# A change to a kernel

A Trainium2 kernel in raw Bass. Each change is traced through the code before it is run; then its result is given, and at the end why.

## The inputs

From the reference program:

~~~python
kernel_name = 'mk_conv_attn_hybrid_d4_conv_nchw128_r2_2c6f0f'
~~~

The reference program's inputs, by name, type and shape:

~~~text
x: float32 [8, 64, 32, 32]
L0_conv_w_theta: float32 [32, 64]
L0_conv_w_phi: float32 [32, 64]
L0_conv_w_g: float32 [32, 64]
L0_conv_w_last: float32 [64, 32]
L1_conv_w_d: float32 [64, 64, 9]
L1_conv_b_d: float32 [64]
L1_conv_w_u: float32 [64, 64, 9]
L1_conv_b_u: float32 [64]
L1_conv_w_r: float32 [64, 64, 9]
L1_conv_b_r: float32 [64]
L1_conv_w_l: float32 [64, 64, 9]
L1_conv_b_l: float32 [64]
L2_attn_Wq: float32 [512, 64]
L2_attn_Wk: float32 [512, 64]
L2_attn_Wv: float32 [512, 64]
L2_attn_Wu: float32 [64, 512]
L2_attn_bu: float32 [64]
L2_ffn_sigma: float32 [16]
L2_ffn_phi: float32 [2048, 16]
L2_ffn_M_u: float32 [4, 3, 64, 64]
L2_ffn_M_phi_plus: float32 [4, 16, 64, 64]
L2_ffn_M_phi_minus: float32 [4, 16, 64, 64]
L2_ffn_log_weights: float32 [4]
L2_ffn_gumbel: float32 [4]
L3_attn_Wq: float32 [64, 64]
L3_attn_bq: float32 [64]
L3_attn_Wk: float32 [64, 64]
L3_attn_bk: float32 [64]
L3_attn_Wv: float32 [64, 64]
L3_attn_bv: float32 [64]
L3_attn_Wo: float32 [64, 64]
L3_attn_bo: float32 [64]
L3_ffn_gate_w: float32 [32, 64]
L3_ffn_gate_b: float32 [32]
L3_ffn_weight1: float32 [32, 65, 256]
L3_ffn_weight2: float32 [32, 257, 64]
~~~

## The kernel

This version passes the check below. Parts that the changes do not touch are left out, as marked.

~~~python
import numpy as np
from contextlib import ExitStack
import concourse.bass as bass
from concourse import mybir
from concourse.alu_op_type import AluOpType as ALU
F32 = mybir.dt.float32
BF16 = mybir.dt.bfloat16
F16 = mybir.dt.float16
ACT = mybir.ActivationFunctionType
AX = mybir.AxisListType
ds = bass.ds
B, C, H, W = 8, 64, 32, 32
T = H * W
P = 2 * C
G = B // 2
HALF = (slice(0, C), slice(C, P))
BANK = 512
# ... lines 18 to 26 left out
    def sb(name, shape, dt=F32):
        return ctx.enter_context(nc.sbuf_tensor(name, shape, dt))
# ... lines 29 to 33 left out
def setup_stage(nc, m, ins):
    WARM = 24
    with ExitStack() as ctx:
        sb, pb, sem = open_pools(nc, ctx)
        w_in, ident_ok, zeroed, const_ok, warm = sem("w_in"), sem("ident_ok"), sem("pads_zeroed"), sem("const_ok"), sem("warmed")
        warm_ps = pb("warm_ps", [P, P])
        with nc.Block() as block:
# ... lines 41 to 55 left out
            def _(pe):
                pe.wait_ge(ident_ok, 1)
                for n in range(WARM):
                    mm = nc.tensor.matmul(warm_ps[:, :], m.ident[:, :], m.ident[:, :], start=True, stop=True)
                mm.then_inc(warm, 1)
            @block.gpsimd
            def _(pool):
                nc.gpsimd.memset(m.ident[:, :], 0.0).then_inc(zeroed, 1)
                nc.gpsimd.memset(m.average[:, :], 0.0).then_inc(zeroed, 1)
                pool.wait_ge(zeroed, 2)
                nc.gpsimd.affine_select(out=m.ident[:, :], in_=m.ident[:, :], compare_op=ALU.not_equal, fill=1.0,
# ... lines 67 to 71 left out
            def _(dve):
# ... lines 73 to 77 left out
                nc.vector.tensor_tensor(m.centre[:, :], m.ident[:, :], m.average[:, :], ALU.subtract)
                nc.vector.tensor_copy(m.ident_bf[:, :], m.ident[:, :])
CB = C // 2
QUAD = 4
NQ = B // QUAD
def nonlocal_stage(nc, m, extra):
# ... lines 84 to 89 left out
    with ExitStack() as ctx:
        sb, pb, sem = open_pools(nc, ctx)
# ... lines 92 to 120 left out
        def rows_of(im):
            return slice(im * CB, (im + 1) * CB)
# ... lines 123 to 127 left out
        with nc.Block() as block:
# ... lines 129 to 152 left out
            def _(pe):
                for p in range(2):
                    mm = nc.tensor.matmul(ps[2][HALF[p], 0:3 * CB], m.w_proj[:, :], m.ident[0:3 * CB, 0:3 * CB], start=True, stop=True)
                mm.then_inc(wt_ok, 1)
                for im in range(QUAD):
                    mm = nc.tensor.matmul(ps[3][rows_of(im), 0:C], m.w_last[:, :], m.ident[0:C, 0:C], start=True, stop=True)
# ... lines 159 to 170 left out
                def values():
                    pe.wait_ge(q_act, 3)
                    pe.wait_ge(q_dve, 5)
                    for half in range(2):
                        for g in (2 * half, 2 * half + 1):
                            for k in range(NB):
                                mm = nc.tensor.matmul(ps[2 + half][:, (g % 2) * BANK + k * C:(g % 2) * BANK + (k + 1) * C], m.x[:, g, k * P:(k + 1) * P],
# ... lines 178 to 201 left out
                def score_t(u):
                    q, c, k = u // (NH * NB), u // NB % NH, u % NB
                    out = [ring[(2 * u + im // 2) % 3][:, (im % 2) * BANK:(im % 2 + 1) * BANK] for im in range(QUAD)]
                    def shifted(pair, start):
                        for im in (2 * pair, 2 * pair + 1):
                            some = slice(im * CB, im * CB + 3)
                            mm = nc.tensor.matmul(out[im], ones[some, :], shift_t[q][some, c * BANK:(c + 1) * BANK], start=start, stop=not start)
# ... lines 209 to 251 left out
                def turn_scale(w):
# ... lines 253 to 255 left out
                    for k in range(NB // NH):
                        mm = nc.tensor.matmul(o_ps[:, k * P:(k + 1) * P], wide[:, q, c * NB // NH + k, :, :].rearrange("p i c -> p (i c)"), m.ident[:, :],
# ... lines 258 to 315 left out
            def _(dve):
# ... lines 317 to 338 left out
                def scale(q):
# ... lines 340 to 342 left out
                    nc.vector.tensor_copy(wide[:, q, :, :, :].rearrange("p k i c -> p (k i) c"),
                                          inv.rearrange("p k i -> p (k i)").to_broadcast([P, NB * QUAD, CB])).then_inc(wide_ok, 1)
# ... lines 345 to 404 left out
def conv_passes(nc, m, lines, first, tag, extra, beside=None):
    LINES = H
    FWD, BWD = LINES - 1, LINES - 2
    with ExitStack() as ctx:
        sb, pb, sem = open_pools(nc, ctx)
# ... lines 410 to 423 left out
        with nc.Block() as block:
            @block.tensor
            def _(pe):
                if beside is not None:
                    beside.tensor_first(pe)
                for n in range(1, FWD + BWD + 1):
# ... lines 430 to 438 left out
                    nc.tensor.matmul(conv[odd], m.ident[:, :], added[n % AHEAD][:, :, :], start=True, stop=False)
# ... lines 440 to 568 left out
def layernorm_stage(nc, m, out_piece, tag, extra=None, by_token=None):
# ... lines 570 to 572 left out
    with ExitStack() as ctx:
        sb, pb, sem = open_pools(nc, ctx)
# ... lines 575 to 583 left out
        with nc.Block() as block:
            @block.tensor
            def _(pe):
# ... lines 587 to 595 left out
                for u in range(N):
# ... lines 597 to 601 left out
                    for j in range(TP):
                        mm = nc.tensor.transpose(back[u % 2][:, j * P:(j + 1) * P], scaled_piece(u)[:, 2 * j:2 * j + 2, :].rearrange("p a c -> p (a c)"), m.ident[:, :])
# ... lines 604 to 619 left out
            def _(dve):
                for u in range(N + 1):
# ... lines 622 to 624 left out
                    if u:
# ... lines 626 to 630 left out
                        nc.vector.tensor_tensor(scaled_piece(u - 1), centred[(u - 1) % (AHEAD + 1)][:, :, :],
                                                inv[:, u - 1, :].to_broadcast([P, 2 * TP, C]), ALU.mult).then_inc(scaled_ok, 1)
# ... lines 633 to 636 left out
WINDOW = 32
CHUNK = 128
SUB = 16
NW = CHUNK // SUB
KEYS = WINDOW + SUB
# ... lines 642 to 645 left out
PER_UNIT = BANK // CHUNK
EARLY = 6
def swap_copies(nc, m, pool, units, done, ready=None):
# ... lines 649 to 656 left out
    for u in units:
        if ready is not None:
            pool.wait_ge(ready, u + 1)
        some = slice(u * PER_UNIT, (u + 1) * PER_UNIT)
        for p in range(2):
            link(nc.gpsimd.tensor_copy(m.swapped[HALF[1 - p], some, WINDOW:PIECE], m.pieces[HALF[p], some, WINDOW:PIECE]))
# ... lines 663 to 681 left out
def window_attention_stage(nc, m, phi_rows):
    NT = 2 * 2 * NW // 2
    LAST = CHUNKS - 1
    SECOND = EARLY * PER_UNIT
    LONG = C + KEYS
    RING = 3
    with ExitStack() as ctx:
        sb, pb, sem = open_pools(nc, ctx)
        queries = sb("queries", [P, 2, NW, HP, SUB])
        xt = [sb(f"win_xt{k}", [P, 4, P]) for k in range(RING)]
        before = sb("win_before", [WINDOW, P])
        shifted = sb("shifted", [P, NT, KEYS])
        probs = sb("win_probs", [P, NT, C])
        probs_t = sb("win_probs_t", [P, 2, 2, 2, P])
        heads_t = sb("win_heads_t", [P, 2, 2, 4, HP, SUB])
        rmax, rsum, rinv = (sb(n, [P, NT]) for n in ("win_max", "win_sum", "win_inv"))
        q_ps = pb("q_ps", [P, 2, HP, CHUNK])
        s_ps = pb("s_ps", [P, 2, BANK])
        t_ps = pb("t_ps", [P, 2, 2, 2, P])
        z_ps = pb("z_ps", [P, 2, 2, 4, HP, SUB])
        o_ps = z_ps[:, 0, 0, 0:2, :, :].rearrange("p j h n -> p (j h n)")
        scored = s_ps[:, :, 0:NW * KEYS].rearrange("p r (v n) -> p r v n", n=KEYS)
        (padded, q_ok, q_act, q_dve, s_ok, cleared, sub_ok, p_ok, pt_ok, pt_act, pt_dve, z_ok, max_ok, sum_ok, inv_ok, n_ok,
         zt_c, o_ok, o_c) = (sem("w_" + n) for n in (
             "padded", "queries", "queries_act", "queries_dve", "scores", "before_cleared", "shifted", "probs", "probs_turned", "pt_act", "pt_dve",
             "heads", "max", "sum", "inv", "normed", "heads_taken", "out", "added"))
        xt_in = [sem(f"w_xt_in{k}") for k in range(RING)]
        MOVES = 6
        def image(p, half):
            return m.pieces if p == half else m.swapped
        def loops(i, d=0):
            return 0 <= i + d <= LAST
        def corners(row):
            return row.rearrange("p (v t k) -> p v t k", t=KEYS // SUB, k=SUB)[:, :, 0::2, :]
        with nc.Block() as block:
            @block.sync
            def _(sp):
                sp.wait_ge(cleared, 1)
                for i in range(CHUNKS):
                    if i in TABLES_AT:
                        hankel_load(m, phi_rows, sp, TABLES_AT.index(i))
                    if i >= RING:
                        sp.wait_ge(z_ok, i - RING + 1)
                    for t in range(4):
                        old = max(WINDOW - t * SUB, 0)
                        if old:
                            src = m.normed[CHUNK - old:CHUNK, i - 1, :] if i % PER_PAIR else before[0:old, :]
                            sp.dma_start(xt[i % RING][0:old, t, :], src).then_inc(xt_in[i % RING], 16)
                        first = t * SUB + old - WINDOW
                        sp.dma_start(xt[i % RING][old:LONG, t, :], m.normed[first:first + LONG - old, i, :]).then_inc(xt_in[i % RING], 16)
            @block.gpsimd
            def _(pool):
                nc.gpsimd.memset(before[:, :], 0.0).then_inc(cleared, 1)
                nc.gpsimd.memset(probs[:, :, KEYS:C], 0.0).then_inc(padded, 1)
                for i in range(CHUNKS):
                    if i == 1:
                        pool.wait_ge(n_ok, 1)
                        swap_copies(nc, m, pool, range(EARLY, 2 * G), m.swapped_early)
                    pool.wait_ge(inv_ok, i + 1)
                    whole = probs[:, :, 0:KEYS]
                    nc.gpsimd.tensor_tensor(whole, whole, rinv[:, :].to_broadcast([P, NT, KEYS]), ALU.mult).then_inc(n_ok, 1)
            @block.tensor
            def _(pe):
                def query(i):
                    if i:
                        pe.wait_ge(q_dve, i)
                        pe.wait_ge(q_act, i)
                    for n in range(HP):
                        for p in range(2):
                            mm = nc.tensor.matmul(q_ps[:, p, n, :], m.win_qk[HALF[p], n, :], m.pieces[HALF[p], i, WINDOW:PIECE], start=True, stop=True)
                    mm.then_inc(q_ok, 1)
                def scores(i):
                    if i == SECOND:
                        pe.wait_ge(m.swap_ok, m.swapped_early + 6)
                    pe.wait_ge(q_act, i + 1)
# ... lines 757 to 764 stand in the diff
                                for c in range(2):
                                    for r in range(2):
                                        j = 4 * high + 2 * jj + c
                                        mm = nc.tensor.matmul(scored[HALF[c], r, 4 * p + 2 * jj + high, :], queries[HALF[r], p, j, :, :].rearrange("p h n -> p (h n)"),
                                                              image(p, r)[HALF[r], i, j * SUB:j * SUB + KEYS], start=False, stop=True, skip_group_check=True)
                    mm.then_inc(s_ok, 1)
                def turn_probs(i):
                    pe.wait_ge(n_ok, i + 1)
                    if i:
                        pe.wait_ge(pt_act, i)
                        pe.wait_ge(pt_dve, i)
                    else:
                        pe.wait_ge(padded, 1)
                    for r in range(2):
                        for p in range(2):
                            for jj in range(2):
                                v = 8 * r + 4 * p + 2 * jj
                                mm = nc.tensor.transpose(t_ps[:, r, p, jj, :], probs[:, v:v + 2, :].rearrange("p a n -> p (a n)"), m.ident[:, :])
                    mm.then_inc(pt_ok, 1)
                def output(i):
                    pe.wait_ge(zt_c, i + 1)
                    for n in range(HP):
                        for p in range(2):
                            mm = nc.tensor.matmul(o_ps[HALF[p], :], m.win_vo[:, n, :], heads_t[:, :, p, :, n, :],
                                                  start=(n == 0), stop=(n == HP - 1), skip_group_check=True)
                    mm.then_inc(o_ok, 1)
                def attend(i):
                    pe.wait_ge(pt_act, i + 1)
                    pe.wait_ge(pt_dve, i + 1)
                    pe.wait_ge(xt_in[i % RING], 16 * MOVES * (i // RING + 1))
                    if i:
                        pe.wait_ge(o_c, i)
                    for p in range(2):
                        for t in range(4):
                            for high in range(2):
                                rows = slice(high * C, high * C + KEYS)
                                for r in range(2):
                                    mm = nc.tensor.matmul(z_ps[HALF[r], high, p, t, :, :].rearrange("p h n -> p (h n)"), xt[i % RING][rows, t, p * C:(p + 1) * C],
                                                          probs_t[rows, r, p, t // 2, (t % 2) * C:(t % 2 + 1) * C], start=True, stop=True)
                    mm.then_inc(z_ok, 1)
                def body(i):
                    if loops(i, 1):
                        scores(i + 1)
                    if loops(i, -1):
                        output(i - 1)
                    turn_probs(i)
                    if loops(i, 2):
                        query(i + 2)
                    attend(i)
                query(0)
                scores(0)
                query(1)
                for i in range(CHUNKS):
                    body(i)
                output(LAST)
            @block.scalar
            def _(act):
                def take_queries(i):
# ... lines 823 to 825 left out
                    nc.scalar.activation(queries[:, 0, :, :, :], q_ps[:, 0, :, :].rearrange("p h (j n) -> p j h n", j=NW), ACT.Copy).then_inc(q_act, 1)
                def exps(i):
# ... lines 828 to 830 left out
                    nc.scalar.activation(probs[:, :, 0:KEYS], shifted[:, :, :], ACT.Exp).then_inc(p_ok, 1)
# ... lines 832 to 853 left out
            def _(dve):
                def take_queries(i):
# ... lines 856 to 858 left out
                    nc.vector.tensor_copy(queries[:, 1, :, :, :], q_ps[:, 1, :, :].rearrange("p h (j n) -> p j h n", j=NW)).then_inc(q_dve, 1)
# ... lines 860 to 862 left out
                def shift(i):
# ... lines 864 to 866 left out
                    for r in range(2):
                        some = slice(r * NT // 2, (r + 1) * NT // 2)
                        nc.vector.tensor_tensor(shifted[:, some, :], scored[:, r, :, :], rmax[:, some].to_broadcast([P, NT // 2, KEYS]), ALU.subtract).then_inc(sub_ok, 1)
                def sums(i):
# ... lines 871 to 873 left out
                    nc.vector.tensor_reduce(rsum[:, :], probs[:, :, 0:KEYS], axis=AX.X, op=ALU.add).then_inc(sum_ok, 1)
# ... lines 875 to 879 left out
                def add(i):
                    dve.wait_ge(o_ok, i + 1)
                    x = m.x_flat[:, i * CHUNK:(i + 1) * CHUNK]
                    nc.vector.scalar_tensor_tensor(out=x, in0=o_ps, scalar=m.win_bias[:, 0:1], in1=x, op0=ALU.add, op1=ALU.add).then_inc(o_c, 1)
# ... lines 884 to 903 left out
FILTERS = 16
SCALES = 4
# ... lines 906 to 925 left out
def spectral_stage(nc, m, phi_rows):
    KP = FILTERS // 2
    SETS = SPANS + 1
    PARTS = ((0, 1), (2, 3), (4,))
    TURN_AT = (2, 4, 6)
    UNITS = G * KP * 2
    with ExitStack() as ctx:
        sb, pb, sem = open_pools(nc, ctx)
# ... lines 934 to 953 left out
        def out_of(lo, cnt, par):
            half, first = lo // (T // 2), lo % (T // 2) // 2
            return o_ps[HALF[par], half, :, first:first + cnt // 2]
# ... lines 957 to 960 left out
        def tokens(g, piece, part):
            some = PARTS[part]
            return ut[g % 2][:, piece, :, some[0]:some[-1] + 1, :, :]
# ... lines 964 to 971 left out
        with nc.Block() as block:
            @block.sync
            def _(sp):
                for g in range(G):
                    for part in range(2):
                        sp.wait_ge(ut_c, len(PARTS) * g + part + 1)
                        some = slice(PARTS[part][0], PARTS[part][-1] + 1)
                        for half in range(2):
                            for piece in range(PIECES16):
                                sp.dma_start(late[g % 2][HALF[half], piece, :, some, :, :], ut[g % 2][HALF[1], piece, :, some, :, :]).then_inc(late_in[g % 2], 16)
# ... lines 982 to 1012 left out
            def _(pe):
                def turn(g, part):
# ... lines 1015 to 1017 left out
                    for n, s in enumerate(PARTS[part]):
                        for par in range(2):
                            src = u if s < SPANS else du
                            first = (SPAN * (SPANS - 1 - s) if s < SPANS else 0) + 1 - par
                            mm = nc.tensor.transpose(turned(g, part)[:, :, n, par, :], src[:, first:first + SPAN - 1:2], m.ident[:, :])
                    mm.then_inc(ut_ok, 1)
                def product(out, g, j, b, s, table, lo, first, last):
                    for n, (hu, hf) in enumerate(PRODUCTS):
                        for a in range(2):
                            mm = nc.tensor.matmul(out[HALF[a], :, :], ut[g % 2][:, hu, b, s, a, :],
                                                  table[:, hf, 2 * j:2 * j + 2, lo + 1 - a:lo + 1 - a + SPAN],
                                                  start=first and n == 0, stop=last and n == len(PRODUCTS) - 1, skip_group_check=True)
                    return mm
                def first_block(out, g, j, b, s, opens):
                    some = slice(2 * j, 2 * j + 2)
                    if b == 0 and j == 0 and s == 0:
                        pe.wait_ge(late_in[g % 2], 128 * (g // 2 + 1))
                    for piece in range(PIECES16):
                        for a in range(2):
                            nc.tensor.matmul(out[HALF[a], :, 0:P + a], late[g % 2][:, piece, b, s, a, :],
                                             m.hankel[:, 0, some, 1 - a:CORNER], start=opens and piece == 0, stop=piece == 1, skip_group_check=True)
                    for n, (hu, hf) in enumerate(PRODUCTS):
                        for a in range(2):
                            mm = nc.tensor.matmul(out[HALF[a], :, P + a:SPAN], ut[g % 2][:, hu, b, s, a, :],
                                                  m.hankel[:, hf, some, CORNER:CORNER + P - a], start=False, stop=n == len(PRODUCTS) - 1, skip_group_check=True)
# ... lines 1043 to 1076 left out
                def autoregressive(g):
# ... lines 1078 to 1083 left out
                    for late in range(2):
                        for seg, (lo, cnt) in enumerate(SEGMENTS):
                            for par in range(2):
                                first = (0 if late else AR - 1) + lo + par
                                bank = (lo // (T // 2), par)
                                mm = nc.tensor.matmul(out_of(lo, cnt, par), ar[:, SCALES - 1 - seg, late, :],
                                                      apart[:, :, first:first + cnt - 1:2], start=bank not in opened, stop=False, skip_group_check=True)
                                opened.add(bank)
                    mm.then_inc(ar_ok, 1)
                def mix(g, j, some):
                    for n in range(2):
                        for seg in some:
                            lo, cnt = SEGMENTS[seg]
                            for table, sums in ((m.mix_hi, sums_hi), (m.mix_lo, sums_hi), (m.mix_hi, sums_lo)):
                                for par in range(2):
                                    mm = nc.tensor.matmul(out_of(lo, cnt, par), table[:, 2 * j + n, SCALES - 1 - seg, par, :],
                                                          sums[:, n, :, par, lo // 2:(lo + cnt) // 2], start=False, stop=False, skip_group_check=True)
# ... lines 1101 to 1191 left out
def linear_attention_stage(nc, m, ins):
# ... lines 1193 to 1196 left out
    with ExitStack() as ctx:
        sb, pb, sem = open_pools(nc, ctx)
# ... lines 1199 to 1207 left out
        s_ps = [pb(f"lin_sps{k}", [P, BANK]) for k in range(2)]
# ... lines 1209 to 1213 left out
        with nc.Block() as block:
# ... lines 1215 to 1218 left out
            def _(pe):
# ... lines 1220 to 1225 left out
                def sum_up(u):
# ... lines 1227 to 1230 left out
                    for t in range(HT4):
                        mm = nc.tensor.matmul(s_ps[g % 2][:, 0:P + 1], kv[u % 2][:, t, 0:P], kv[u % 2][:, t, P:2 * P + 1],
# ... lines 1233 to 1248 left out
                for g in range(G):
                    pe.wait_ge(pq_ok, g + 1)
                    pe.wait_ge(s_c, G)
                    for half in HALVES:
                        if g and half == 0:
                            pe.wait_ge(o_c, 2 * g)
                        for t in range(HT4):
                            tile = half * HT4 + t
                            mm = nc.tensor.matmul(big[half][:, t, 0:P + NH], q_e[g % 2][:, tile * P:(tile + 1) * P], sums[:, g, :], start=True, stop=True)
# ... lines 1258 to 1260 left out
                    for n, half in enumerate(HALVES):
# ... lines 1262 to 1264 left out
                        for t in range(HT4):
                            mm = nc.tensor.transpose(s_ps[half][:, t * P:(t + 1) * P], heads[:, half * HT4 + t, :], m.ident[:, :])
# ... lines 1267 to 1279 left out
            def _(act):
# ... lines 1281 to 1294 left out
                for g in range(G):
                    if g + 1 < G:
                        exp_queries(g + 1)
                    for n, half in enumerate(HALVES):
# ... lines 1299 to 1301 left out
                        nc.scalar.copy(heads_t[:, half * BANK:(half + 1) * BANK], s_ps[half][:, :]).then_inc(t_c, 1)
# ... lines 1303 to 1305 left out
            def _(dve):
                def take_keys(u):
# ... lines 1308 to 1310 left out
                    nc.vector.tensor_tensor(kv[u % 2][:, :, 0:2 * P], big[u % 2][:, :, :],
                                            m.lin_rows[:, :, :].rearrange("p a (b c) -> p b (a c)", b=1).to_broadcast([P, HT4, 2 * P]), ALU.add).then_inc(kv_c, 1)
# ... lines 1313 to 1316 left out
                def mask(g):
                    dve.wait_ge(s_ok, 2 * g + 2)
                    nc.vector.tensor_tensor(sums[:, g, 0:P], s_ps[g % 2][:, 0:P], m.lin_mask[:, :], ALU.mult).then_inc(ksum, 1)
                    nc.vector.tensor_scalar(sums[:, g, P:P + NH], m.lin_mask[:, ::HEAD_DIM], s_ps[g % 2][:, P:P + 1], None, ALU.mult).then_inc(s_c, 1)
# ... lines 1321 to 1325 left out
                for u in range(UNITS):
# ... lines 1327 to 1329 left out
                    if u and u % 2 == 0:
                        mask(u // 2 - 1)
                phi_queries(0)
                mask(G - 1)
                for g in range(G):
                    for n, half in enumerate(HALVES):
                        part = inv[:, half * HT4:(half + 1) * HT4, :]
                        dve.wait_ge(v_ok, 2 * g + n + 1)
                        nc.vector.tensor_scalar(part, big[half][:, :, P:P + NH], m.eps[:, 0:1], None, ALU.add).then_inc(d_ok, 1)
# ... lines 1339 to 1343 left out
                        nc.vector.tensor_tensor(heads[:, half * HT4:(half + 1) * HT4, :].rearrange("p t (h d) -> p t h d", d=HEAD_DIM),
                                                big[half][:, :, 0:P].rearrange("p t (h d) -> p t h d", d=HEAD_DIM),
                                                part.to_broadcast([P, HT4, NH, HEAD_DIM]), ALU.mult).then_inc(h_ok, 1)
# ... lines 1347 to 1361 left out
def expert_stage(nc, m, ins, out):
    with ExitStack() as ctx:
        sb, pb, sem = open_pools(nc, ctx)
# ... lines 1365 to 1392 left out
        with nc.Block() as block:
# ... lines 1394 to 1408 left out
            def _(pe):
                for p in range(2):
                    mm = nc.tensor.transpose(a_ps[0:C, p * EXPERTS:(p + 1) * EXPERTS], (m.gate, m.ex_b2)[p][:, :], m.ident[0:EXPERTS, 0:EXPERTS])
                mm.then_inc(g_t, 1)
                for n in range(G * 2):
                    g, half = n // 2, n % 2
# ... lines 1415 to 1423 left out
                    for t in range(4):
                        mm = nc.tensor.transpose(t_ps[n % 2][:, t * P:(t + 1) * P], m.normed[:, g * 8 + half * 4 + t, :], m.ident[:, :])
                    mm.then_inc(x_t, 1)
                pe.wait_ge(x_c, 2 * G)
                for q in range(QUADS):
                    pe.wait_ge(keep_ok, q + 1)
                    for half in range(2):
                        if q:
                            pe.wait_ge(k_c, half + 1)
                        for t in range(4):
                            tile = half * 4 + t
                            mm = nc.tensor.transpose(t_ps[half][:, t * P:(t + 1) * P], kept[q][:, tile * P:(tile + 1) * P], m.ident[:, :])
# ... lines 1436 to 1443 left out
                for q in range(GROUPS):
                    for e in range(STRIPS):
                        mm = nc.tensor.matmul(h_ps[q // 4][e * STRIP:(e + 1) * STRIP, q % 4, :], pooled[:, q * STRIPS + e, :], m.ex_w1[:, q * STRIPS + e, :],
                                              start=True, stop=True, skip_group_check=True)
                    if q % 4 == 3:
                        mm.then_inc(h_ok, 1)
                for n in range(GROUPS // 2):
# ... lines 1451 to 1453 left out
                    for k in range(4):
                        mm = nc.tensor.transpose(t_ps[n % 2][:, k * P:(k + 1) * P], hidden[:, 2 * n + k // 2, (k % 2) * P:(k % 2 + 1) * P], m.ident[:, :])
                    mm.then_inc(ht_ok, 1)
                pe.wait_ge(ht_c, GROUPS // 2)
                for e in range(0, EXPERTS, 2):
                    for t in range(HT):
                        for p in range(2):
                            mm = nc.tensor.matmul(b_ps[HALF[p], e // 2 * B:(e // 2 + 1) * B], m.ex_w2[:, e + p, t, :],
                                                  hidden_t[:, (e + p) // STRIPS, t, (e + p) % STRIPS, :], start=(t == 0), stop=(t == HT - 1), skip_group_check=True)
                mm.then_inc(m_ok, 1)
                pe.wait_ge(m_c, 2)
                for q in range(QUADS):
                    mm = nc.tensor.transpose(a_ps[:, q * C:(q + 1) * C], made[:, 4 * q:4 * q + 4, :].rearrange("c b e -> c (b e)"), m.ident[0:C, 0:C])
# ... lines 1467 to 1476 left out
            def _(act):
# ... lines 1478 to 1481 left out
                for n in range(2 * G):
                    g, half = n // 2, n % 2
# ... lines 1484 to 1486 left out
                    nc.scalar.copy(xt[:, g, half * 4:half * 4 + 4, :], t_ps[n % 2][:, :].rearrange("p (t c) -> p t c", c=P)).then_inc(x_c, 1)
                for q in range(QUADS):
                    for half in range(2):
                        act.wait_ge(k_t, 2 * q + half + 1)
                        nc.scalar.copy(kept_t[q][:, half * 4:half * 4 + 4, :], t_ps[half][:, :].rearrange("p (t c) -> p t c", c=P)).then_inc(k_c, 1)
# ... lines 1492 to 1497 left out
                for b in range(B):
                    if b % 4 >= 2:
                        rows = slice((b % 4) * EXPERTS, (b % 4 + 1) * EXPERTS)
                        nc.scalar.copy(spread[rows, b // 2, (b % 2) * C:(b % 2 + 1) * C], a_ps[rows, (b // 4) * C:(b // 4 + 1) * C]).then_inc(s_ca, 1)
            @block.vector
            def _(dve):
# ... lines 1504 to 1539 left out
                for p in range(2):
                    nc.vector.tensor_tensor(made[:, :, p::2].rearrange("c b e -> c e b"), b_ps[HALF[p], 0:B * EXPERTS // 2].rearrange("c (e b) -> c e b", b=B),
                                            b2_t[:, p::2].to_broadcast([C, EXPERTS // 2, B]), ALU.add).then_inc(m_c, 1)
                dve.wait_ge(s_t, 1)
                for b in range(B):
                    if b % 4 < 2:
                        rows = slice((b % 4) * EXPERTS, (b % 4 + 1) * EXPERTS)
# ... lines 1547 to 1562 left out
    sb, pb, sem = open_pools(nc, ctx)
# ... lines 1564 to 1571 left out
def weight_loads(m, raw, ins, sp):
# ... lines 1573 to 1576 left out
    def row(name, n):
        return ins[name].rearrange("(a c) -> a c", a=1).to_broadcast([P, n])
# ... lines 1579 to 1589 left out
    for p in range(2):
        cols = slice(p * C, (p + 1) * C)
        load(m.win_bias[HALF[p], 0:1], column("L2_attn_bu"))
# ... lines 1593 to 1608 left out
class LateWeights:
    def __init__(self, nc, m, raw, phi_rows, ctx):
        sb, pb, sem = open_pools(nc, ctx)
# ... lines 1612 to 1614 left out
        self.mask = sb("win_mask", [SUB, KEYS])
# ... lines 1616 to 1625 left out
        (self.edges, self.pad_ok, self.turned_ok, self.taken, self.phi_ok, self.t_ok, self.t_c, self.qk_ok, self.qk_c, self.vo_ok, self.sig_ok,
         self.row_ok, self.exp_ok, self.step, self.pstep, self.diag_ok, self.gain_ok, self.mk, self.rows_out, self.pick_ok) = (sem("ws_" + n) for n in (
# ... lines 1628 to 1639 left out
    def turn_taps(self, n, some):
        for s in some:
            for po in range(2):
                first = 2 * s - po + 1
                mm = self.nc.tensor.transpose(self.turned[:, s, po, :], self.padded[:, n, first:first + 2, :].rearrange("o t i -> o (t i)"), self.m.ident[0:C, 0:C])
# ... lines 1645 to 1655 left out
    def tensor(self, pe, n):
        nc, m, raw = self.nc, self.m, self.raw
        if n in (1, 2):
            for k in range(4 * (n - 1), 4 * n):
                mm = nc.tensor.transpose(self.phi_ps[:, k * P:(k + 1) * P], raw.phi[:, k, :], m.ident[:, :])
            if n == 2:
                mm.then_inc(self.phi_ok, 1)
        if n in (3, 4):
            for h in range(4 * (n - 3), 4 * (n - 2)):
                mm = nc.tensor.transpose(self.wut_ps[0:C, h, :], raw.wu[:, h * C:(h + 1) * C], m.ident[0:C, 0:C])
# ... lines 1666 to 1729 left out
    def vector(self, dve, n):
# ... lines 1731 to 1750 left out
        if n == 6:
            dve.wait_ge(self.pstep, 5)
            nc.vector.tensor_scalar(self.phi_n[:, :], self.phi_ps[:, :], size[:, 2:3], None, ALU.mult).then_inc(self.pstep, 1)
        if n == 7:
            dve.wait_ge(self.pstep, 6)
            nc.vector.tensor_copy(self.phi_t[:, 0, SPAN:SPAN + NEAR], self.phi_n[:, 0:NEAR]).then_inc(self.row_ok, 1)
        if n == 8:
            dve.wait_ge(self.row_ok, 2)
            nc.vector.tensor_tensor(self.phi_t[:, 1, SPAN:SPAN + NEAR], self.phi_n[:, 0:NEAR], self.phi_t[:, 0, SPAN:SPAN + NEAR], ALU.subtract).then_inc(self.row_ok, 1)
        if n == 9:
            dve.wait_ge(self.sig_ok, 2)
            nc.vector.tensor_tensor(size[:, 3:4], size[:, 0:1], raw.sigma[:, 0:1], ALU.mult).then_inc(self.pstep, 1)
            dve.wait_ge(self.pstep, 7)
            nc.vector.tensor_scalar(self.diag[:, :], m.ident[0:FILTERS, 0:FILTERS], size[:, 3:4], None, ALU.mult).then_inc(self.diag_ok, 1)
        if n == 10:
            dve.wait_ge(self.t_ok, 1)
            nc.vector.tensor_copy(self.wut[:, :, :], self.wut_ps[0:C, :, :]).then_inc(self.t_c, 1)
        if n == 11:
            dve.wait_ge(self.qk_ok, 1)
            nc.vector.tensor_scalar(m.win_qk[:, :, :].rearrange("p n c -> p (n c)"), self.qk_ps[:, :, :].rearrange("p h c -> p (h c)"), C ** -0.5, None, ALU.mult).then_inc(self.qk_c, 1)
        if n == 12:
            dve.wait_ge(self.exp_ok, 1)
            nc.vector.reciprocal(col[:, 2:3], col[:, 1:2]).then_inc(self.step, 1)
            dve.wait_ge(self.step, 3)
            nc.vector.tensor_scalar(m.soft[:, :], m.soft[:, :], col[:, 2:3], None, ALU.mult).then_inc(self.step, 1)
            dve.wait_ge(self.step, 4)
            nc.vector.tensor_reduce(m.best[:, :], m.soft[:, :], axis=AX.X, op=ALU.max).then_inc(self.pick_ok, 1)
        if n in (17, 18):
            r = n - 17
            dve.wait_ge(self.vo_ok, 1)
            nc.vector.tensor_copy(m.win_vo[HALF[r], :, :], self.vo_ps[HALF[r], r::2, :])
        if n == 15:
            dve.wait_ge(self.gain_ok, 1)
            nc.vector.tensor_copy(m.gain[:, :], self.gain_ps[:, 0, 0:FILTERS]).then_inc(self.pick_ok, 1)
    def stores(self, block):
        @block.sync
        def _(sp):
            sp.wait_ge(self.row_ok, 3)
            sp.dma_start(self.phi_rows[:, :, 0:SPAN + NEAR], self.phi_t[:, :, 0:SPAN + NEAR]).then_inc(self.rows_out, 16)
            sp.wait_ge(self.both_ok, 3)
            sp.dma_start(self.phi_rows[:, :, SPAN + NEAR:PHI_ROW], self.phi_t[:, :, SPAN + NEAR:PHI_ROW]).then_inc(self.rows_out, 16)
            sp.wait_ge(self.rows_out, 32)
    def masks(self, pool):
        nc, m, mask, mk = self.nc, self.m, self.mask, self.mk
        blocks = m.lin_mask[:, :].rearrange("p (h d) -> p h d", d=HEAD_DIM)
        nc.gpsimd.memset(m.lin_mask[:, :], 1.0).then_inc(mk, 1)
        nc.gpsimd.memset(mask[:, :], 0.0).then_inc(mk, 1)
        pool.wait_ge(mk, 2)
        nc.gpsimd.affine_select(out=blocks, in_=blocks, compare_op=ALU.is_ge, fill=0.0, base=0,
                                pattern=[[-HEAD_DIM, P // HEAD_DIM], [0, HEAD_DIM]], channel_multiplier=1).then_inc(mk, 1)
        pool.wait_ge(mk, 3)
        nc.gpsimd.affine_select(out=blocks, in_=blocks, compare_op=ALU.is_ge, fill=0.0, base=HEAD_DIM - 1,
                                pattern=[[HEAD_DIM, P // HEAD_DIM], [0, HEAD_DIM]], channel_multiplier=-1).then_inc(mk, 1)
        pool.wait_ge(mk, 4)
        nc.gpsimd.affine_select(out=mask[:, :], in_=mask[:, :], compare_op=ALU.is_ge, fill=MASKED, base=-1,
                                pattern=[[1, KEYS]], channel_multiplier=-1).then_inc(mk, 1)
        pool.wait_ge(mk, 5)
# ... lines 1808 to 1816 stand in the diff
        nc.gpsimd.tensor_tensor(both[:, :], self.phi_n[:, 0:NEAR], self.phi_n[:, SPAN:T], ALU.add).then_inc(self.both_ok, 1)
        pool.wait_ge(self.both_ok, 1)
        nc.gpsimd.tensor_copy(phi_t[:, 0, far], both[:, :]).then_inc(self.both_ok, 1)
        pool.wait_ge(self.both_ok, 2)
        nc.gpsimd.tensor_tensor(phi_t[:, 1, far], both[:, :], phi_t[:, 0, far], ALU.subtract).then_inc(self.both_ok, 1)
def spectral_mixing(nc, m, block, step, weights):
    @block.gpsimd
    def _(pool):
        done = [0]
        def link(ins_):
            done[0] += 1
            ins_.then_inc(step, 1)
            pool.wait_ge(step, done[0])
        weights.masks(pool)
        weights.both_parts(pool)
        pool.wait_ge(weights.pick_ok, 1)
        pick, free, shares, gains = m.pick[:, 0, :], m.pick[:, 1, :], m.pick[:, 2:4, :], m.gains
        link(nc.gpsimd.tensor_scalar(pick, m.soft[:, :], m.best[:, :], None, ALU.is_equal))
        link(nc.gpsimd.tensor_scalar(free, pick, -1.0, 1.0, ALU.mult, ALU.add))
        for i in range(1, SCALES):
            for j in range(i):
                link(nc.gpsimd.tensor_tensor(pick[:, i:i + 1], pick[:, i:i + 1], free[:, j:j + 1], ALU.mult))
        link(nc.gpsimd.tensor_tensor(pick, pick, m.soft[:, :], ALU.subtract))
        link(nc.gpsimd.tensor_tensor(shares[:, 0, :], pick, m.soft[:, :], ALU.add))
        link(nc.gpsimd.tensor_scalar(shares[HALF[0], 1, :], shares[HALF[0], 0, :], 1.0, None, ALU.mult))
        link(nc.gpsimd.tensor_scalar(shares[HALF[1], 1, :], shares[HALF[1], 0, :], -1.0, None, ALU.mult))
        pool.wait_ge(weights.pick_ok, 2)
        for i in range(SCALES):
            for sign in range(2):
                link(nc.gpsimd.tensor_scalar(gains[:, sign, i, :], m.gain[:, :], shares[:, sign, i:i + 1], None, ALU.mult))
            link(nc.gpsimd.tensor_scalar(m.ar[:, i, :], m.ar[:, i, :], shares[:, 0, i:i + 1], None, ALU.mult))
            if i:
                link(nc.gpsimd.tensor_tensor(m.ar[:, i, :], m.ar[:, i, :], m.ar[:, i - 1, :], ALU.add))
        pool.wait_ge(m.mats_in, 64)
        for sign, mats in ((0, m.plus), (1, m.minus)):
            for i in range(SCALES):
                by_filter = mats[:, i, :].rearrange("p (k e) -> p k e", e=C)
                link(nc.gpsimd.tensor_tensor(by_filter, by_filter, gains[:, sign, i, :].to_broadcast([P, FILTERS, C]), ALU.mult))
                if i:
                    link(nc.gpsimd.tensor_tensor(mats[:, i, :], mats[:, i, :], mats[:, i - 1, :], ALU.add))
class MixPieces:
    def __init__(self, nc, m, ctx):
        sb, pb, sem = open_pools(nc, ctx)
        self.nc, self.m = nc, m
        self.sizes = sb("mix_sizes", [P, 2 * SCALES])
        self.col, self.cell, self.ones = sb("mix_col", [P, 1]), sb("mix_cell", [1, 1]), sb("mix_ones", [1, P])
        self.scale = sb("mix_up", [P, 1])
        self.table = [sb(f"mix_table{k}", [P, FILTERS * C]) for k in range(2)]
        self.row_ps, self.bound_ps = pb("mix_row_ps", [1, P]), pb("mix_bound_ps", [P, 1])
        self.edge_ok = sem("mp_edge_tokens")
        (self.ones_ok, self.size_ok, self.col_ok, self.row_ok, self.cell_ok, self.bound_ok, self.down_ok, self.scale_ok, self.made) = (sem("mp_" + n) for n in (
            "ones", "sizes", "column", "row", "cell", "bound", "scale_down", "scale_up", "pool_step"))
    def scalar_first(self, act):
        pass
    def tensor_first(self, pe):
        pass
    def taps_ready(self, pe, n, fwd):
# ... lines 1874 to 1886 left out
            nc.vector.tensor_reduce(self.col[:, :], self.sizes[:, :], axis=AX.X, op=ALU.max).then_inc(self.col_ok, 1)
        if n == 11:
            dve.wait_ge(self.row_ok, 1)
            nc.vector.tensor_reduce(self.cell[:, :], self.row_ps[:, :], axis=AX.X, op=ALU.max).then_inc(self.cell_ok, 1)
        if n == 13:
            dve.wait_ge(self.bound_ok, 1)
            nc.vector.tensor_scalar(m.mix_down[:, :], self.bound_ps[:, :], 1.0 / MIX_SIZE, TINY, ALU.mult, ALU.max).then_inc(self.down_ok, 1)
        if n == 14:
            dve.wait_ge(self.down_ok, 1)
            nc.vector.reciprocal(self.scale[:, :], m.mix_down[:, :]).then_inc(self.scale_ok, 1)
    def tensor(self, pe, n):
        nc, m = self.nc, self.m
        if n == 10:
            pe.wait_ge(self.col_ok, 1)
            nc.tensor.matmul(self.row_ps[:, :], self.col[:, :], m.ident[:, :], start=True, stop=True).then_inc(self.row_ok, 1)
        if n == 12:
            pe.wait_ge(self.cell_ok, 1)
            pe.wait_ge(self.ones_ok, 1)
            nc.tensor.matmul(self.bound_ps[:, :], self.ones[:, :], self.cell[:, :], start=True, stop=True).then_inc(self.bound_ok, 1)
    def pool(self, pool):
        nc, m, done = self.nc, self.m, [0]
        def link(ins_):
            done[0] += 1
            ins_.then_inc(self.made, 1)
            pool.wait_ge(self.made, done[0])
        pool.wait_ge(self.scale_ok, 1)
        ar = m.ar[:, :, :].rearrange("p i k -> p (i k)")
        link(nc.gpsimd.tensor_scalar(ar, ar, self.scale[:, 0:1], None, ALU.mult))
        for i in range(SCALES):
            for mats in (m.plus, m.minus):
                link(nc.gpsimd.tensor_scalar(mats[:, i, :], mats[:, i, :], self.scale[:, 0:1], None, ALU.mult))
            for par, op in ((0, ALU.add), (1, ALU.subtract)):
                whole = self.table[par][:, :].rearrange("p (k e) -> p k e", e=C)
                link(nc.gpsimd.tensor_tensor(self.table[par][:, :], m.plus[:, i, :], m.minus[:, i, :], op))
                link(nc.gpsimd.tensor_copy(m.mix_hi[:, :, i, par, :], whole))
                link(nc.gpsimd.tensor_tensor(m.mix_lo[:, :, i, par, :], whole, m.mix_hi[:, :, i, par, :], ALU.subtract))
def hankel_load(m, phi_rows, sp, k):
    first = k * PIECES16 * PHI_ROW + SPAN - 2 * (P - 1) - 1
    late = first + 2 * C
    for piece in range(PIECES16):
        whole = bass.AP(phi_rows.tensor, first + piece * PHI_ROW + CORNER, [[2, P], [1, NEAR + 1 - CORNER]])
        sp.dma_start(m.hankel[:, piece, k, CORNER:], whole).then_inc(m.table_in[k // 2], 16)
    corner = bass.AP(phi_rows.tensor, late, [[2, C], [1, CORNER]])
    sp.dma_start(m.hankel[HALF[1], 0, k, 0:CORNER], corner).then_inc(m.table_in[k // 2], 16)
    corner_low = bass.AP(phi_rows.tensor, late + PHI_ROW, [[2, C], [1, CORNER]])
    sp.dma_start(m.hankel[HALF[0], 0, k, 0:CORNER], corner_low).then_inc(m.table_in[k // 2], 16)
def hankel_sum_load(m, phi_rows, sp, q):
    for k in range(4 * q, 4 * q + 4):
        for piece in range(PIECES16):
            src = bass.AP(phi_rows.tensor, (k * PIECES16 + piece) * PHI_ROW + SPAN + NEAR + 1, [[2, P], [1, 2 * SPAN + 1]])
            sp.dma_start(m.hankel_sum[:, piece, k, :], src).then_inc(m.sum_in[q], 16)
def hybrid_program(nc, ins, out):
    with ExitStack() as whole:
        sb, pb, sem = open_pools(nc, whole)
        m = Memory()
        m.x = sb("x", [P, G, T])
        m.x_flat = m.x[:, :, :].rearrange("p g t -> p (g t)")
# ... lines 1944 to 1950 stand in the diff
        half = FILTERS * SCALES * C
        m.mix_hi = words[:, 0:half].bitcast(F16).rearrange(pieces, k=FILTERS, s=SCALES, a=2)
        m.mix_lo = words[:, half:2 * half].bitcast(BF16).rearrange(pieces, k=FILTERS, s=SCALES, a=2)
        m.mix_down = sb("mix_down", [P, 1])
        m.lin_q, m.lin_o, m.lin_kv = sb("lin_q", [P, P]), sb("lin_o", [P, P]), sb("lin_kv", [P, 2, P])
        m.lin_bias, m.lin_rows, m.lin_mask = sb("lin_bias", [P, 2]), sb("lin_rows", [P, 2, P]), sb("lin_mask", [P, P])
        m.gate, m.gate_b, m.ex_b2 = sb("gate_w", [EXPERTS, C]), sb("gate_b", [P, 1]), sb("ex_b2", [EXPERTS, C])
        m.w_in, m.mats_in, m.ex_in = sem("weights_in"), sem("mats_in"), sem("ex_in")
        m.table_in = [sem(f"table_in{j}") for j in range(FILTERS // 2)]
        m.x_in = [sem(f"x_in{q}") for q in range(2)]
        m.sum_in = [sem(f"sums_in{q}") for q in range(FILTERS // 4)]
        phi_rows = nc.dram_tensor("phi_rows", (FILTERS, PIECES16, PHI_ROW), F16).ap()
        with nc.cleanup_on_exit(), ExitStack() as ctx:
            sb, pb, sem = open_pools(nc, ctx)
            m.rows, m.cols = sb("rows", [P, H, B, ROWP]), sb("cols", [P, W, B, ROWP])
            m.taps_hi, m.taps_lo = sb("taps_hi", [P, 4, SHIFTS, P], F16), sb("taps_lo", [P, 4, SHIFTS, P], BF16)
            m.conv_bias = sb("conv_bias", [P, 4])
            m.w_proj = sb("w_proj", [3 * CB, C])
            m.w_last = sb("w_last", [C, C // 2])
            m.plus, m.minus = (sb("m_" + n, [P, SCALES, FILTERS * C]) for n in ("plus", "minus"))
            m.soft, m.best, m.pick = sb("pick_soft", [P, SCALES]), sb("pick_best", [P, 1]), sb("pick_weights", [P, 4, SCALES])
            m.gain, m.gains = sb("filter_gain", [P, FILTERS]), sb("filter_gains", [P, 2, SCALES, FILTERS])
            raw = raw_weights(nc, ctx)
            mixing_step = sem("mixing_step")
            def loads(block):
                @block.sync
                def _(sp):
                    weight_loads(m, raw, ins, sp)
            setup_stage(nc, m, ins)
            nonlocal_stage(nc, m, loads)
            vertical_passes(nc, m, raw, phi_rows, mixing_step)
            horizontal_passes(nc, m)
        with ExitStack() as late:
            sb, pb, sem = open_pools(nc, late)
            m.normed = sb("normed", [P, G * T // 128, 128])
            with ExitStack() as filters:
                sb, pb, sem = open_pools(nc, filters)
                m.hankel = sb("hankel", [P, PIECES16, FILTERS, NEAR + 1], F16)
                with ExitStack() as ctx:
                    sb, pb, sem = open_pools(nc, ctx)
                    m.pieces, m.swapped = sb("pieces", [P, CHUNKS, PIECE]), sb("pieces_swapped", [P, CHUNKS, PIECE])
                    window_norm_stage(nc, m)
                    window_attention_stage(nc, m, phi_rows)
                sb, pb, sem = open_pools(nc, filters)
                m.hankel_sum = sb("hankel_sum", [P, PIECES16, FILTERS, 2 * SPAN + 1], F16)
                spectral_norm_stage(nc, m, phi_rows)
                spectral_stage(nc, m, phi_rows)
            with ExitStack() as ctx:
                sb, pb, sem = open_pools(nc, ctx)
                m.ex_w1, m.ex_w2 = sb("ex_w1", [C + 1, EXPERTS, HIDDEN]), sb("ex_w2", [P, EXPERTS, HT, C])
                def first_weights(block, out_ok, n):
                    @block.sync
                    def _(sp):
                        expert_load_first(nc, m, ins, sp)
                norm_stage(nc, m, "l", first_weights)
                linear_attention_stage(nc, m, ins)
                norm_stage(nc, m, "e")
# ... lines 2008 to 2021 left out
~~~

## The check

Each version is built for the chip and then run in the instruction-level simulator with its race detector on. The run must end, and the outputs must be finite and agree with the reference within bounds. A version can fail by a data race, a semaphore race, a deadlock, NaN or inf, wrong values, a read of memory that it has not written, or a refusal by the build. The simulator fills memory that was never written with NaN and refuses most reads of bytes that still belong to an earlier tile. The race detector takes semaphore waits and drains, with what follows from them, as order. Queue order serves between TensorE's matmuls and transposes, except in the row-tile case below; on another engine it does not order a compute instruction's write after an earlier compute instruction's read, whatever the distance. It also counts as data races, when nothing orders them, two engines on one PSUM bank and 32-partition quadrant, reads included; two matmuls from different row tiles of one tiling mode into one bank and quadrant; and two Pool instructions in which different Q7 cores both read or both write the same 16 partitions, the cores being counted from each operand's start partition. A wait on an engine's compute instruction covers its earlier compute instructions. Most reads of SBUF or PSUM bytes last written under another tensor's name are refused, padding included.

## Change 1, to the kernel above

~~~diff
--- before.py
+++ after.py
@@ -757,8 +757,10 @@
                     pe.wait_ge(q_dve, i + 1)
                     if i:
                         pe.wait_ge(sub_ok, i * 2)
-                    for r in range(2):
-                        nc.tensor.matmul(corners(s_ps[:, r, 0:NW * KEYS]), m.win_rows[:, :], corners(m.win_mask[:, :]), start=True, stop=True, skip_group_check=True)
+                    for c in range(2):
+                        for r in range(2):
+                            nc.tensor.matmul(corners(s_ps[HALF[c], r, 0:NW * KEYS]), m.win_rows[HALF[r], :], corners(m.win_mask[HALF[r], :]),
+                                             start=True, stop=True, skip_group_check=True)
                     for p in range(2):
                         for jj in range(2):
                             for high in range(2):
@@ -1808,9 +1810,14 @@
         nc.gpsimd.affine_select(out=mask[:, :], in_=mask[:, :], compare_op=ALU.is_ge, fill=MASKED, base=WINDOW,
                                 pattern=[[-1, KEYS]], channel_multiplier=1).then_inc(mk, 1)
         pool.wait_ge(mk, 6)
-        for n in range(NW):
-            nc.gpsimd.tensor_copy(m.win_mask[:, n * KEYS:(n + 1) * KEYS], mask[:, :])
-            nc.gpsimd.tensor_copy(m.win_rows[:, n * SUB:(n + 1) * SUB], m.ident[0:SUB, 0:SUB])
+        nc.gpsimd.memset(m.win_mask[:, :], 0.0).then_inc(mk, 1)
+        nc.gpsimd.memset(m.win_rows[:, :], 0.0).then_inc(mk, 1)
+        pool.wait_ge(mk, 9)
+        for half in range(2):
+            some = slice(half * C, half * C + SUB)
+            nc.gpsimd.tensor_copy(m.win_mask[some, :].rearrange("p (v k) -> p v k", k=KEYS), mask[:, :].rearrange("p (v k) -> p v k", v=1).to_broadcast([SUB, NW, KEYS]))
+            for n in range(C // SUB):
+                nc.gpsimd.tensor_copy(m.win_rows[some, n * SUB:(n + 1) * SUB], m.ident[0:SUB, 0:SUB])
     def both_parts(self, pool):
         nc, both, phi_t, far = self.nc, self.both, self.phi_t, slice(SPAN + NEAR, PHI_ROW)
         pool.wait_ge(self.pstep, 6)
@@ -1944,7 +1951,7 @@
         m.ident, m.ident_bf = sb("ident", [P, P]), sb("ident_bf", [P, P], BF16)
         m.average, m.centre, m.eps = sb("average", [P, P]), sb("centre", [P, P]), sb("eps", [P, 1])
         m.win_qk, m.win_vo = sb("win_qk", [P, HP, P]), sb("win_vo", [P, HP, C])
-        m.win_mask, m.win_rows, m.win_bias = sb("win_maskb", [SUB, NW * KEYS], BF16), sb("win_rows", [SUB, P], BF16), sb("win_bias", [P, 1])
+        m.win_mask, m.win_rows, m.win_bias = sb("win_maskb", [P, NW * KEYS], BF16), sb("win_rows", [P, C], BF16), sb("win_bias", [P, 1])
         m.swap_ok = sem("pieces_swapped_ok")
         m.mix, m.ar = sb("mix", [P, FILTERS, SCALES, 2, C]), sb("ar", [P, SCALES, AR * C])
         words, pieces = m.mix[:, :, :, :, :].rearrange("p k s a e -> p (k s a e)"), "p (k s a e) -> p k s a e"
~~~

### Trace

1. The diff, hunk by hunk.
- Hunk 1, `scores(i)` on TensorE: two mask matmuls become four, over `c` and `r`. The output is `s_ps[HALF[c], r, ...]`, the operands `m.win_rows[HALF[r], :]` and `m.win_mask[HALF[r], :]`. It touches banks r = 0, 1 of `s_ps`. No wait is changed.
- Hunk 2, `masks(pool)` on GpSimd: two memsets are added, each incrementing `mk`, followed by `pool.wait_ge(mk, 9)`. The copy loop over `NW` becomes a loop over `half`, writing partitions 0..15 and 64..79 of `win_mask` and `win_rows`.
- Hunk 3: `win_mask` goes from `[SUB, NW * KEYS]` to `[P, NW * KEYS]`; `win_rows` from `[SUB, P]` to `[P, C]`.

2. Shapes of hunk 1. `NW = 128 // 16 = 8`, `KEYS = 48`, `NW * KEYS = 384`. `corners` splits 384 into v = 8, t = 3, k = 16 and keeps t = 0, 2, so 256 columns. The stationary operand is [64, 64], so K = 64 and M = 64. The moving operand is [64, 256] in bf16, as is the stationary one. Both operands start at partition 64r, and the output at partition 64c. The output has 64 partitions and lies inside one bank of 512 fp32. The operands are legal for TensorE.

3. Banks and row tiles. The four matmuls in order:
- (c0, r0): row tile 0, bank 0, partitions 0..63.
- (c0, r1): row tile 64, bank 1, partitions 0..63.
- (c1, r0): row tile 0, bank 0, partitions 64..127.
- (c1, r1): row tile 64, bank 1, partitions 64..127.

Do two row tiles meet in one bank? The bank index and the row tile are both `r`. The score matmuls that follow write `scored[HALF[c], r, ...]` from `queries[HALF[r], ...]`, so bank r again sees row tile r alone. The pairing by `r` closes this.

4. Written-bits. The Trainium skill, "PSUM — Partial Sum Buffer", states that a starting matmul clears the bits of its whole bank on the quadrants it writes, and that a later matmul adds where the bit is set and overwrites where it is clear. Each mask matmul has `start=True` and covers two quadrants of one bank; the four cover disjoint bank-quadrant pairs and none clears another's bits. The score matmuls with `start=False` then add onto the corner columns and overwrite t = 1. For i ≥ 1, `pe.wait_ge(sub_ok, i * 2)` orders the writes after both subtracts of the previous chunk.

5. Values. `out[m, n]` sums `win_rows[k, m] * win_mask[k, n]` over 64 rows. Rows 0..15 of each half hold four copies of the 16 × 16 identity (`C // SUB = 4`, columns 0..63) and eight copies of `mask`. Rows 16..63 of each half are zero from the memsets. So `out[m, n] = mask[m % 16, n % 48]`, which is what the K = 16 form produced on 128 partitions. The memsets cover both tensors whole under their own names, so no unwritten byte is read.

6. Space. Per partition `win_mask` stays at 768 bytes, since an allocation reserves its bytes on all partitions, and `win_rows` shrinks from 256 to 128 bytes.

7. The count on `mk`. The semaphore is created as `"ws_mk"` in `LateWeights.__init__`. The printed increments in `masks`, in order:
- `memset(m.lin_mask...)`: 1.
- `memset(mask...)`: 2, then `wait_ge(mk, 2)`.
- first `affine_select` on `blocks`: 3, then `wait_ge(mk, 3)`.
- second on `blocks`: 4, then `wait_ge(mk, 4)`.
- first on `mask` (`base=-1`): 5, then `wait_ge(mk, 5)`.
- second on `mask` (`base=WINDOW`): 6, then `wait_ge(mk, 6)`.

Is an increment hidden between these? The function is printed up to `pool.wait_ge(mk, 5)`, and hunk 2 opens at line 1808 with the last `affine_select`, so the body is complete. Each passing wait equals the running count: 2, 3, 4, 5, 6. That agrees with a start at 0 and no other incrementer.

8. The new wait. `memset(m.win_mask...)` raises `mk` to 7 and `memset(m.win_rows...)` to 8. The next line is `pool.wait_ge(mk, 9)`. Can a ninth increment arrive? The copies after the wait carry no `then_inc`, and they sit behind the wait on the same queue. `both_parts` increments `both_ok`, `spectral_mixing` increments `step`, and the printed `vector` lines use `pstep`, `step`, `row_ok` and others, never `mk`. Is `masks` called twice? The only printed call is `weights.masks(pool)` in `spectral_mixing`; a second call would in any case lie behind this wait or be preceded by a first call that stops here. Parts of `LateWeights` are left out. An increment from another engine there would have let the passing waits at 3 to 6 be met by different increments, which the check refuses. The semaphore tops out at 8 and GpSimd stops at the wait for 9.

9. What follows from the stop. `weights.both_parts(pool)` comes next on the same queue and never runs, so `both_ok` stays at 0. In `stores`, `sp.wait_ge(self.both_ok, 3)` is never met. The block cannot end, and `window_attention_stage` is never reached.

10. Anything met earlier than the wait? The two memsets are GpSimd writes into SBUF over 128 partitions. They write different tensors and follow `wait_ge(mk, 6)`. Do they count as two Pool instructions in which different cores write the same 16 partitions? Both start at partition 0, so each core writes its own 16 partitions in both. No earlier access to `win_mask` or `win_rows` is printed.

11. The copies behind the wait. For half = 1 the output starts at partition 64 and the input at partition 0, with 16 partitions each. Cores are counted from each operand's start partition, so core 0 does every one of these copies; reads of `mask` and `m.ident[0:16]` and the writes all come from one core. Could the build refuse them? A GpSimd `tensor_copy` from one half to the other stands in `swap_copies`; the Trainium skill, "GPSIMD Engine Reference", lists partitions 0..15 and 64..79 among those core 0 can address, though for another access path. `to_broadcast([SUB, NW, KEYS])` on a [16, 1, 48] view has the same form as the `m.lin_rows` use, a size-one middle axis widened. No printed line points to a refusal. None of these copies executes, since they lie behind step 8.

12. Weighing. Hunks 1 and 3 close on banks, bits, values and space. The one fault is a count: eight increments on `mk` against a wait for nine, on the engine that supplies all of them. It holds on every schedule and is met in `vertical_passes`, long before the changed matmuls. A build refusal of the new copies would come earlier but has little support. The forecast is a hang at `pool.wait_ge(mk, 9)`.

Verdict before the run: it deadlocks (chance of passing: 2 in 100).

### Result

The version deadlocked.

~~~text
DeadlockException: Deadlock detected!
simulate(): machine quiescent with 17 timeline(s) still parked — deadlock:
  Core 0: PL is stuck at I-3865 (TensorCo
~~~

## Trying a fix

Steps 7 and 8 of the trace found it: `mk` reaches 6, the two new memsets raise it to 8, and `pool.wait_ge(mk, 9)` has no ninth increment. The message's PL at I-3865 is likely GpSimd at that wait; the line is cut before it names the semaphore.

~~~diff
--- before.py
+++ after.py
@@ -1813,5 +1813,5 @@
         nc.gpsimd.memset(m.win_mask[:, :], 0.0).then_inc(mk, 1)
         nc.gpsimd.memset(m.win_rows[:, :], 0.0).then_inc(mk, 1)
-        pool.wait_ge(mk, 9)
+        pool.wait_ge(mk, 8)
         for half in range(2):
             some = slice(half * C, half * C + SUB)
~~~

A wait for 8 is met exactly when both memsets have completed, so the copies follow the zeros, including on partitions 64 to 79, which the memsets write from core 4 and the copies from core 0. `both_ok` then covers the copies before the full-width Pool work. Bank, row tile and written-bits pair up by `r`. What remains is that the copies and split matmuls have never run. Chance of passing: 91 in 100.

The patched version passed the check.

The run confirms that 8 increments are enough and that the two-half copies and the four mask matmuls pass together; no run tested a hunk alone, and the patched version was not run on a chip. The patch cures the fault: the wait still places both memsets ahead of the copies, and nothing of the change is given up. The other printed waits on `mk`, 2 to 6, match their counts and need no mending.

## Why change 1 failed

The rule, from the code: a wait is met only if that many increments are issued ahead of it or by another engine. Before the change, the copies stood behind `pool.wait_ge(mk, 6)` alone, which the six earlier increments met.

A chip would hang too (not run): the Trainium skill, "Debugging Trainium Hangs", names an unsatisfiable semaphore wait as a usual cause of a hang.

The trace in hindsight. Steps 7 and 8 decided it, and their count holds.

Step 7 gave the semaphore's name as `"ws_mk"`, but the list of names is left out and only the prefix `"ws_"` is printed. Step 8 rested partly on left-out parts of `LateWeights`, and its argument that the check refuses an increment from another engine goes too far: one ordered after the earlier waits, or after the increments that they counted, would be safe and could have supplied the ninth. The deadlock shows that none arrived. Step 12 placed the stop in `vertical_passes`, whose body is not printed.

The first run settles the build doubt of step 11: the cross-half copies and the `to_broadcast([SUB, NW, KEYS])` view were accepted. The patched version keeps the four mask matmuls, the memsets and the copies and passes, which bears out steps 3 to 5, 10 and 11 in the simulator; on a chip, not run.

To carry over. When a change appends `then_inc` instructions and a new `wait_ge` to a semaphore chain on one engine, count every increment from the semaphore's first use and compare the total with the new wait value, using the existing waits as checkpoints.
